# A change to a kernel

A Trainium2 kernel in raw Bass. Each change is traced through the code before it is run; then its result is given, and at the end why.

## The inputs

From the reference program:

~~~python
kernel_name = 'mk_metaformer_d1_conv_nchw384_r4_fc019b'
~~~

The reference program's inputs, by name, type and shape:

~~~text
x: float32 [1, 96, 48, 48]
L0_conv_w_qkv: float32 [288, 96]
L0_conv_b_qkv: float32 [288]
L0_conv_w_dw: float32 [288, 1, 3, 3]
L0_conv_b_dw: float32 [288]
L0_conv_w_proj: float32 [96, 96]
L0_conv_b_proj: float32 [96]
L0_conv_temperature: float32 [8, 1, 1]
L0_conv_a1: float32 [1]
L0_conv_a2: float32 [1]
L0_conv_a3: float32 [1]
L0_conv_a4: float32 [1]
L0_ffn_gate_w: float32 [96, 4]
L0_ffn_gate_b: float32 [4]
L0_ffn_w1: float32 [4, 96, 384]
L0_ffn_b1: float32 [4, 384]
L0_ffn_w2: float32 [4, 384, 96]
L0_ffn_b2: float32 [4, 96]
~~~

## The kernel

This version passes the check below. Parts that the changes do not touch are left out, as marked.

~~~python
import concourse.bass as bass
from concourse import mybir
from contextlib import ExitStack
F32 = mybir.dt.float32
F32R = mybir.dt.float32r
BF16 = mybir.dt.bfloat16
I32 = mybir.dt.int32
ALU = mybir.AluOpType
ACT = mybir.ActivationFunctionType
AX = mybir.AxisListType
C = 96
IMG = 48
TOK = IMG * IMG
POOL = IMG // 2
PIX = POOL * POOL
PAD = POOL + 2
HEADS = 8
DH = C // HEADS
KEEP = (DH // 2, DH * 2 // 3, DH * 3 // 4, DH * 4 // 5)
E = 4
HID = 4 * C
HT = HID // 128
NH = E * HT
CH = 384
NCH = TOK // CH
TPC = CH // 128
NT = TOK // 128
# ... lines 28 to 34 stand in the diff
HP = PIX // 2
P_QKV = 0
# ... lines 37 to 43 stand in the diff
P_B2 = P_A + 4
P_END = P_B2 + E
K_ID = 0
K_BLK = K_ID + 128
# ... lines 48 to 55 stand in the diff
        def sb(name, shape, dt=F32):
            return ctx.enter_context(nc.sbuf_tensor(name, shape, dt))
        def sem(name):
            return ctx.enter_context(nc.semaphore(name))
        psum = ctx.enter_context(nc.psum_tensor("psum", [128, 8 * BANK], F32))
        def bank(b, rows=C, cols=BANK, at=0):
            return psum[0:rows, b * BANK + at:b * BANK + at + cols]
        xs = sb("xs", [C, TOK])
        pars = sb("pars", [C + 1, P_END])
        cst = sb("cst", [128, K_END])
        ident = cst[:, K_ID:K_ID + 128]
        ident_b = sb("ident_b", [128, 128], BF16)
        sel_b = sb("sel_b", [128, E * C], BF16)
        sels = sb("sels", [3 * E, E * C])
        gate_r = sb("gate_r", [C + 1, 2 * E], F32R)
        w1s = sb("w1s", [C + 1, E * HID])
        w1_hi = sb("w1_hi", [C + 1, E * HID], F32R)
        w1_lo = sb("w1_lo", [C + 1, E * HID], F32R)
        w2s = sb("w2s", [128, NH * C])
        w2_hi = sb("w2_hi", [128, NH * C], F32R)
        w2_lo = sb("w2_lo", [128, NH * C], F32R)
        xT = sb("xT", [128, NT * C])
# ... lines 78 to 100 stand in the diff
        sc_blk = sb("sc_blk", [C, C])
        sc = sb("sc", [C, DH])
        nmax = sb("nmax", [C, 1])
        ex = sb("ex", [C, DH])
        above = sb("above", [C, DH * DH])
        equal = sb("equal", [C, DH * DH])
        rank = sb("rank", [C, DH])
# ... lines 108 to 113 stand in the diff
        go = sb("go", [C, PIX])
        pr = sb("pr", [C, PIX])
        g8 = sb("g8", [128, NT * 2 * E])
        vprod = sb("vprod", [C, 2 * PIX])
        gs = sb("gs", [128, NT * E])
        gm = sb("gm", [128, NT])
        ge = sb("ge", [128, NT * E])
# ... lines 121 to 123 left out
        gparts = sb("gparts", [128, NT * 3 * E], BF16)
        gateT = sb("gateT", [128, TOK], BF16)
        gb = sb("gb", [C, 2 * CH])
        hf = sb("hf", [128, 2 * 2 * CH])
        h_hi = sb("h_hi", [128, HB * 2 * CH], F32R)
        h_lo = sb("h_lo", [128, HB * 2 * CH], F32R)
        yg = sb("yg", [C, 2 * CH])
        x_in = sem("x_in")
        xt_in = [sem(f"xt_in{i}") for i in range(2)]
# ... lines 133 to 149 stand in the diff
        kconv_done, k_ready = sem("kconv_done"), sem("k_ready")
        qtap_done, qconv_done = sem("qtap_done"), sem("qconv_done")
        vprod_done, v_ready = sem("vprod_done"), sem("v_ready")
        ssq_done, rnorm_done = sem("ssq_done"), sem("rnorm_done")
        qkT_done, qkT_copied = sem("qkT_done"), sem("qkT_copied")
        rk_spread, score_done = sem("rk_spread"), sem("score_done")
# ... lines 156 to 163 stand in the diff
        l1_done, gelu_done, h_split, l2_done = sem("l1_done"), sem("gelu_done"), sem("h_split"), sem("l2_done")
        gb_done, gb_copied, y_gated, acc_done = sem("gb_done"), sem("gb_copied"), sem("y_gated"), sem("acc_done")
        out_done = sem("out_done")
        block = ctx.enter_context(nc.Block())
        def padded(g):
            return pooled[:, g * PAD * PAD:(g + 1) * PAD * PAD].rearrange("p (a b) -> p a b", b=PAD)
        def tap(g, t, r0=0, rows=POOL):
            dy, dx = divmod(t, 3)
# ... lines 172 to 177 stand in the diff
        def _(sp):
            hw = NT // 2 * C
            sp.dma_start(xT[:, 0:hw], xt[:, 0:hw]).then_inc(xt_in[0], 16)
            sp.dma_start(pars[:, :], par).then_inc(par_in, 16)
            sp.dma_start(w1s[0:C, :].rearrange("p (e h) -> p e h", e=E),
                         w1.rearrange("e d h -> d e h")).then_inc(w1_in, 16)
            sp.dma_start(w1s[C:C + 1, :], b1).then_inc(w1_in, 16)
            sp.dma_start(w2s[:, :].rearrange("p (j d) -> p j d", d=C),
                         w2.rearrange("e (t p) d -> p (e t) d", p=128)).then_inc(w2_in, 16)
            with sp.Fori(0, NCH) as c:
                sp.wait_ge(acc_done, c * E + E)
                sp.dma_start(out[:, bass.ds(c * CH, CH)], cols(xs, c)).then_inc(out_done, 16)
# ... lines 190 to 230 stand in the diff
                    if e:
                        pool.wait_ge(acc_done, c * E + e)
                    pool.tensor_tensor(cols(xs, c), cols(xs, c), cols(yg, e % 2), ALU.add).then_inc(acc_done, 1)
        @block.scalar
        def _(act):
            hw = NT // 2 * C
            act.dma_start(cst[:, :], const).then_inc(cst_in, 16)
            act.dma_start(xT[:, hw:], xt[:, hw:]).then_inc(xt_in[1], 16)
            act.dma_start(sels[:, :], sel).then_inc(sel_in, 16)
            act.dma_start(xs[:, :], x).then_inc(x_in, 16)
# ... lines 241 to 252 stand in the diff
                                   bias=pars[0:C, P_BDW + 2:P_BDW + 3]).then_inc(vprod_done, 1)
                else:
                    if t >= 3:
# ... lines 256 to 283 stand in the diff
                act.wait_ge(av_done, b + 1)
                act.activation(go[:, b * HP:(b + 1) * HP], bank(6 + b, cols=HP), ACT.Gelu).then_inc(gelu_o, 1)
            for b in range(2):
# ... lines 287 to 306 stand in the diff
                    if not (first and p < 2):
                        act.wait_ge(h_split, 2 * (c * NPAIR + p - 1))
                    act.activation(cols(hf, p % 2, 2 * CH).rearrange("p (j n) -> p j n", n=CH),
# ... lines 310 to 316 stand in the diff
                            act.activation(gateT[0:3 * E, b * 768:(b + 1) * 768],
# ... lines 318 to 324 stand in the diff
            with act.Fori(1, NCH) as c:
                chunk(c)
            for q in range(NPAIR - LAG, NPAIR):
                gates(NCH - 1, q)
        @block.vector
        def _(dve):
            chain = [0]
            def link(ins):
# ... lines 333 to 345 stand in the diff
                    z = slice(half * NT // 2, (half + 1) * NT // 2)
                    for k in tiles:
                        ready(k)
                        ins = dve.bn_stats(stats[:, k * 6:(k + 1) * 6], src(k))
                    link(ins)
                    for k in tiles:
                        ins = dve.bn_aggr(mv[:, 2 * k:2 * k + 2], stats[:, k * 6:(k + 1) * 6])
# ... lines 353 to 377 stand in the diff
                for b in range(2):
                    o = grid(qkc[:, b * HP:(b + 1) * HP])
                    i = tap(0, t, b * POOL // 2, POOL // 2)
                    if t == 0:
                        ins = dve.tensor_scalar(o, i, w, pars[0:C, P_BDW:P_BDW + 1], ALU.mult, ALU.add)
                    else:
                        dve.wait_ge(qtap_done, 2 * (t - 1) + b + 1)
                        ins = dve.scalar_tensor_tensor(o, i, w, o, ALU.mult, ALU.add)
# ... lines 386 to 392 stand in the diff
            link(dve.tensor_tensor(rk_blk[:, :], bank(1, cols=C), cst[0:C, K_BLK:K_BLK + C], ALU.mult))
            dve.wait_ge(score_done, 1)
            link(dve.scalar_tensor_tensor(sc_blk[:, :], bank(0, cols=C), rqt[:, 0:1], rk_blk[:, :], ALU.mult, ALU.mult))
            link(dve.tensor_reduce(sc[:, :], sc_blk[:, :].rearrange("p (h d) -> p d h", d=DH), AX.X, ALU.add))
            dve.tensor_reduce(nmax[:, :], sc[:, :], AX.X, ALU.max, negate=True).then_inc(nmax_done, 1)
# ... lines 398 to 404 left out
            link(dve.tensor_reduce(rank[:, :], sq3(above), AX.X, ALU.add))
            dve.wait_ge(exp_done, 1)
            for i, k in enumerate(KEEP):
                ins = dve.scalar_tensor_tensor(kept[:, i * DH:(i + 1) * DH], rank[:, :], float(k), ex[:, :],
                                               ALU.is_lt, ALU.mult, accum_out=ksum[:, i:i + 1])
# ... lines 410 to 419 stand in the diff
                              ALU.mult).then_inc(att_ready, 1)
# ... lines 421 to 447 stand in the diff
                link(dve.reciprocal(gm[:, :], gm[:, :]))
                link(dve.tensor_tensor(g3(gs), g3(ge), per_e(gm), ALU.mult))
                g4 = lambda t: t[:, :].rearrange("p (t i j) -> p t i j", i=E, j=E)
                gother = g3(gs).unsqueeze(2).broadcast_to([128, NT, E, E])
                gown = g3(gs).unsqueeze(3).broadcast_to([128, NT, E, E])
# ... lines 453 to 460 left out
                link(dve.tensor_scalar(gm[:, :], gm[:, :], 1e-9, None, ALU.add))
                link(dve.reciprocal(gm[:, :], gm[:, :]))
                link(dve.tensor_tensor(g3(gate), g3(gate), per_e(gm), ALU.mult))
                part = gparts[:, :].rearrange("p (t k e) -> p t k e", k=3, e=E)
                link(dve.tensor_copy(part[:, :, 0], g3(gate)))
# ... lines 466 to 481 stand in the diff
                    dve.wait_ge(gelu_done, n + 1)
                    if not (first and p < HB):
                        dve.wait_ge(l2_done, 2 * (n - HB + 1))
                    h = cols(hf, p % 2, 2 * CH)
                    hi, lo = cols(h_hi, p % HB, 2 * CH), cols(h_lo, p % HB, 2 * CH)
# ... lines 487 to 496 stand in the diff
            with dve.Fori(1, NCH) as c:
                chunk(c)
            for q in range(NPAIR - LAG, NPAIR):
# ... lines 500 to 534 stand in the diff
                    at = g * PIX + b * HP + t * C
                    ins = pe.transpose(bank(4 + 2 * g + b, cols=C, at=t * C), qkc[:, at:at + C], ident[0:C, 0:C])
                ins.then_inc(qkT_done, 1)
            pe.wait_ge(pool_done, 18)
# ... lines 539 to 555 stand in the diff
            pe.wait_ge(v_ready, 8)
            for b in range(2):
                pe.matmul(bank(6 + b, cols=HP), attT[:, :], vc[:, b * HP:(b + 1) * HP],
                          start=True, stop=True).then_inc(av_done, 1)
            for b in range(2):
# ... lines 561 to 634 stand in the diff
            for q in range(NPAIR - LAG, NPAIR):
                second_product(NCH - 1, q)
def _constants():
    import numpy as np
# ... lines 639 to 681 left out
~~~

## The check

Each version is built for the chip and then run in the instruction-level simulator with its race detector on. The run must end, and the outputs must be finite and agree with the reference within bounds. A version can fail by a data race, a semaphore race, a deadlock, NaN or inf, wrong values, a read of memory that it has not written, or a refusal by the build. The simulator fills memory that was never written with NaN and refuses most reads of bytes that still belong to an earlier tile.

## Change 1, to the kernel above

~~~diff
--- before.py
+++ after.py
@@ -28,7 +28,9 @@
 HALF = NCH // 2
 NPAIR = NH // 2
 LAG = 2
-GATE_STEP = 2
+IDLE = (0, 0, 0, 0, 0, 0, 0, 0)
+BY_SCALAR = (1, 4)
+QKV_BANKS = (0, 1, 2, 3, 6, 7)
 HB = 3
 BANK = 512
 TB = PIX // C
@@ -37,7 +39,8 @@
 P_PROJ = P_QKV + 3 * C
 P_GATE = P_PROJ + C
 P_DW = P_GATE + E
-P_BDW = P_DW + 27
+P_SPLIT = P_DW + 27
+P_BDW = P_SPLIT
 P_BPROJ = P_BDW + 3
 P_TEMP = P_BPROJ + 1
 P_A = P_TEMP + 1
@@ -48,8 +51,11 @@
 K_TRI = K_BLK + C
 K_TRIE = K_TRI + DH * DH
 K_END = K_TRIE + E * E
-def last_pair(e):
-    return (HT * e + HT - 1) // 2
+QKV_ORDER = [(g, c) for half in range(2) for g in (2, 1, 0) for c in range(half * HALF, (half + 1) * HALF)]
+def finished(q, first):
+    if first:
+        return {3: (0, 1), 4: (2,), 5: (3,)}.get(q, ())
+    return tuple(e for e in range(E) if (HT * e + HT - 1) // 2 == q)
 def build(nc, x, xt, par, b1, w1, w2, const, sel, out):
     ctx = ExitStack()
     with ctx:
@@ -78,23 +84,32 @@
         xnT = sb("xnT", [128, NT * C])
         stats = sb("stats", [128, NT * 6])
         mv = sb("mv", [128, NT * 2])
-        xn = sb("xn", [C + 1, TOK])
+        xn = sb("xn", [C, TOK])
         xn_hi = sb("xn_hi", [C + 1, TOK], F32R)
         xn_lo = sb("xn_lo", [C + 1, TOK], F32R)
         var = sb("var", [128, NT])
         seed = sb("seed", [128, NT])
         nhalf = sb("nhalf", [128, NT])
         newton = sb("newton", [128, NT])
+        newton2 = sb("newton2", [128, NT])
+        nmr = sb("nmr", [128, NT])
         pooled = sb("pooled", [C, 3 * PAD * PAD])
         qkc = sb("qkc", [C, 2 * PIX])
         qkT = sb("qkT", [C, 2 * PIX])
         vc = sb("vc", [C, PIX])
-        diag = sb("diag", [C, 9 * C])
+        par_hi = sb("par_hi", [C + 1, P_SPLIT], F32R)
+        par_lo = sb("par_lo", [C + 1, P_SPLIT], F32R)
+        diag_hi = sb("diag_hi", [C, 9 * C], F32R)
+        diag_lo = sb("diag_lo", [C, 9 * C], F32R)
+        kp_hi = sb("kp_hi", [C, PAD * PAD], F32R)
+        kp_lo = sb("kp_lo", [C, PAD * PAD], F32R)
+        idle_b = sb("idle_b", [128, BANK], BF16)
         sqj = sb("sqj", [C, PIX])
         ssq = sb("ssq", [C, 2])
         n2 = sb("n2", [C, 2])
         n2h = sb("n2h", [C, 2])
         n2t = sb("n2t", [C, 2])
+        n2u = sb("n2u", [C, 2])
         rnorm = sb("rnorm", [C, 2])
         rqt = sb("rqt", [C, 1])
         rk_blk = sb("rk_blk", [C, C])
@@ -108,6 +123,7 @@
         kept = sb("kept", [C, 4 * DH])
         ksum = sb("ksum", [C, 4])
         coef = sb("coef", [C, 4])
+        scaled = sb("scaled", [C, 4 * DH])
         att = sb("att", [C, DH])
         att_blk = sb("att_blk", [C, C])
         attT = sb("attT", [C, C])
@@ -133,17 +149,17 @@
         sel_in = sem("sel_in")
         par_in, cst_in, w1_in, w2_in = sem("par_in"), sem("cst_in"), sem("w1_in"), sem("w2_in")
         ones_set = sem("ones_set")
-        rows_set = sem("rows_set")
+        idle_set = sem("idle_set")
+        par_split = sem("par_split")
+        kp_split = sem("kp_split")
         lastrow_set = sem("lastrow_set")
         ident_set = sem("ident_set")
         diag_set = sem("diag_set")
         sel_set = sem("sel_set")
         w_split = sem("w_split")
         dve_chain = sem("dve_chain")
-        act_chain = sem("act_chain")
-        pool_chain = sem("pool_chain")
         ln = [{n: sem(f"ln{i}_{n}") for n in
-               ("stats", "normed", "turned", "xn")} for i in range(2)]
+               ("rstd", "by_vector", "by_scalar", "turned", "hi", "lo")} for i in range(2)]
         x2T_done = sem("x2T_done")
         gate_split = sem("gate_split")
         qkv_done, pool_done = sem("qkv_done"), sem("pool_done")
@@ -156,8 +172,7 @@
         nmax_done, exp_done = sem("nmax_done"), sem("exp_done")
         att_ready, attT_done, attT_copied = sem("att_ready"), sem("attT_done"), sem("attT_copied")
         av_done, gelu_o, proj_done, proj_ready = sem("av_done"), sem("gelu_o"), sem("proj_done"), sem("proj_ready")
-        x2_ready = sem("x2_ready")
-        split_hi, split_lo = sem("split_hi"), sem("split_lo")
+        x2_ready = [sem("x2_ready_vector"), sem("x2_ready_gpsimd")]
         gscore_done, gscore_copied, gsub_done, gexp_done, gparts_done = (
             sem("gscore_done"), sem("gscore_copied"), sem("gsub_done"), sem("gexp_done"), sem("gparts_done"))
         gT_done, gT_copied = sem("gT_done"), sem("gT_copied")
@@ -172,6 +187,15 @@
             return padded(g)[:, r0 + dy:r0 + dy + rows, dx:dx + POOL]
         def grid(ap):
             return ap.rearrange("p (a b) -> p a b", b=POOL)
+        def turn_bank(i, c):
+            return c % 2 if i == 1 and c < HALF else 4 + c % 2
+        def tap_of(t, ap, b):
+            dy, dx = divmod(t, 3)
+            r = b * POOL // 2 + dy
+            return ap[:, :].rearrange("p (a b) -> p a b", b=PAD)[:, r:r + POOL // 2, dx:dx + POOL]
+        def x2_views(b, y):
+            xv = xs[:, b * TOK // 2:(b + 1) * TOK // 2].rearrange("p (a y b x) -> p y a b x", y=2, b=POOL, x=2)
+            return xv[:, y], grid(pr[:, b * HP:(b + 1) * HP]).unsqueeze(3).broadcast_to([C, POOL // 2, POOL, 2])
         def cols(ap, c, n=CH):
             return ap[:, bass.ds(c * n, n)]
         @block.sync
@@ -190,41 +214,58 @@
             sp.wait_ge(out_done, 16 * NCH)
         @block.gpsimd
         def _(pool):
-            chain = [0]
-            def link(ins):
-                chain[0] += 1
-                ins.then_inc(pool_chain, 1)
-                pool.wait_ge(pool_chain, chain[0])
+            def low(dst, src, hi, done):
+                return pool.tensor_tensor(dst, src, hi.bitcast(F32), ALU.subtract).then_inc(done, 1)
             pool.memset(pooled[:, :], 0.0).then_inc(ones_set, 1)
-            pool.memset(gateT[:, :].bitcast(F32), 0.0).then_inc(ones_set, 1)
-            pool.wait_ge(par_in, 16)
-            pool.wait_ge(cst_in, 16)
-            for t in range(9):
-                pool.tensor_scalar(diag[:, t * C:(t + 1) * C], ident[0:C, 0:C],
-                                   pars[0:C, P_DW + 9 + t:P_DW + 10 + t], None, ALU.mult).then_inc(diag_set, 1)
-            pool.memset(sel_b[:, :].bitcast(F32), 0.0).then_inc(sel_set, 1)
-            pool.wait_ge(sel_set, 1)
-            pool.wait_ge(sel_in, 16)
-            pool.tensor_copy(sel_b[0:3 * E, :], sels[:, :]).then_inc(sel_set, 1)
-            pool.wait_ge(sel_set, 2)
-            pool.wait_ge(gate_split, 1)
-            pool.tensor_tensor(gate_r[:, E:2 * E], pars[:, P_GATE:P_GATE + E], gate_r[:, 0:E].bitcast(F32),
-                               ALU.subtract).then_inc(gate_split, 1)
-            pool.wait_ge(gate_split, 2)
+            pool.wait_ge(ones_set, 1)
             pool.memset(xn_hi[C:C + 1, :].bitcast(F32), 1.0).then_inc(lastrow_set, 1)
             pool.memset(xn_lo[C:C + 1, :].bitcast(F32), 0.0).then_inc(lastrow_set, 1)
             pool.wait_ge(lastrow_set, 2)
+            pool.wait_ge(par_in, 16)
+            pool.wait_ge(par_split, 1)
+            low(par_lo[:, :], pars[:, 0:P_SPLIT], par_hi[:, :], par_split)
+            pool.wait_ge(par_split, 2)
+            pool.wait_ge(cst_in, 16)
+            for c in range(NCH):
+                pool.wait_ge(ln[0]["hi"], c + 1)
+                low(cols(xn_lo, c)[0:C], cols(xn, c), cols(xn_hi, c)[0:C], ln[0]["lo"])
+                for t in range(3 * c, 3 * c + 3):
+                    src, dst = ((par_hi, diag_hi), (par_lo, diag_lo))[t // 9]
+                    w = P_DW + 9 + t % 9
+                    pool.tensor_scalar(dst[:, t % 9 * C:(t % 9 + 1) * C], ident[0:C, 0:C],
+                                       src[0:C, w:w + 1].bitcast(F32), None, ALU.mult).then_inc(diag_set, 1)
+            pool.wait_ge(kp_split, 1)
+            low(kp_lo[:, :], pooled[:, PAD * PAD:2 * PAD * PAD], kp_hi[:, :], kp_split)
             for t in range(1, 9):
                 pool.wait_ge(vprod_done, t + 1)
                 if t >= 2:
                     pool.wait_ge(v_ready, t - 1)
                 pool.tensor_tensor(vc[:, :], vc[:, :], vprod[:, (t % 2) * PIX:(t % 2 + 1) * PIX],
                                    ALU.add).then_inc(v_ready, 1)
-            pool.wait_ge(v_ready, 8)
             pool.wait_ge(w_split, 2)
-            pool.tensor_tensor(w1_lo[:, :], w1s[:, :], w1_hi[:, :].bitcast(F32), ALU.subtract).then_inc(w_split, 1)
-            pool.tensor_tensor(w2_lo[:, :], w2s[:, :], w2_hi[:, :].bitcast(F32), ALU.subtract).then_inc(w_split, 1)
+            low(w1_lo[:, :], w1s[:, :], w1_hi[:, :], w_split)
+            pool.wait_ge(w_split, 3)
+            low(w2_lo[:, :], w2s[:, :], w2_hi[:, :], w_split)
             pool.wait_ge(w_split, 4)
+            pool.wait_ge(gate_split, 1)
+            low(gate_r[:, E:2 * E], pars[:, P_GATE:P_GATE + E], gate_r[:, 0:E], gate_split)
+            pool.wait_ge(gate_split, 2)
+            pool.wait_ge(x_in, 16)
+            pool.wait_ge(proj_ready, 2)
+            for y in range(2):
+                xv, pv = x2_views(1, y)
+                pool.tensor_tensor(xv, xv, pv, ALU.add).then_inc(x2_ready[1], 1)
+            for c in range(NCH):
+                pool.wait_ge(ln[1]["hi"], c + 1)
+                low(cols(xn_lo, c)[0:C], cols(xn, c), cols(xn_hi, c)[0:C], ln[1]["lo"])
+            pool.wait_ge(ln[1]["lo"], NCH)
+            pool.memset(gateT[:, :].bitcast(F32), 0.0).then_inc(ones_set, 1)
+            pool.memset(sel_b[:, :].bitcast(F32), 0.0).then_inc(sel_set, 1)
+            pool.wait_ge(sel_set, 1)
+            pool.wait_ge(ones_set, 2)
+            pool.wait_ge(sel_in, 16)
+            pool.tensor_copy(sel_b[0:3 * E, :], sels[:, :]).then_inc(sel_set, 1)
+            pool.wait_ge(sel_set, 2)
             for c in range(NCH):
                 for e in range(E):
                     pool.wait_ge(y_gated, c * E + e + 1)
@@ -241,12 +282,26 @@
             act.wait_ge(cst_in, 16)
             act.activation(ident_b[:, :], ident, ACT.Copy).then_inc(ident_set, 1)
             act.wait_ge(par_in, 16)
+            act.activation(par_hi[:, :], pars[:, 0:P_SPLIT], ACT.Copy).then_inc(par_split, 1)
             act.activation(gate_r[:, 0:E], pars[:, P_GATE:P_GATE + E], ACT.Copy).then_inc(gate_split, 1)
-            for c in range(NCH):
-                act.wait_ge(ln[0]["turned"], c + 1)
-                act.activation(cols(xn, c)[0:C], bank(4 + c % 2, cols=CH), ACT.Copy).then_inc(ln[0]["xn"], 1)
-            act.wait_ge(pool_done, 6)
-            for t in range(9):
+            def normalise(i, c, src):
+                act.wait_ge(ln[i]["rstd"], c // HALF + 1)
+                for k in range(c * TPC, (c + 1) * TPC):
+                    act.activation(xnT[:, k * C:(k + 1) * C], src(k), ACT.Identity, scale=seed[:, k:k + 1],
+                                   bias=nmr[:, k:k + 1]).then_inc(ln[i]["by_scalar"], 1)
+            def take(i, c):
+                act.wait_ge(ln[i]["turned"], c + 1)
+                act.activation(cols(xn_hi, c)[0:C], bank(turn_bank(i, c), cols=CH), ACT.Copy)
+                act.activation(cols(xn, c), bank(turn_bank(i, c), cols=CH), ACT.Copy).then_inc(ln[i]["hi"], 1)
+            for half in range(2):
+                normalise(0, BY_SCALAR[half], lambda k: xT[:, k * C:(k + 1) * C])
+                for c in range(half * HALF, (half + 1) * HALF):
+                    take(0, c)
+            act.wait_ge(w1_in, 32)
+            act.activation(w1_hi[:, :], w1s[:, :], ACT.Copy).then_inc(w_split, 1)
+            act.wait_ge(w2_in, 16)
+            act.activation(w2_hi[:, :], w2s[:, :], ACT.Copy).then_inc(w_split, 1)
+            def v_product(t):
                 w = pars[0:C, P_DW + 18 + t:P_DW + 19 + t]
                 if t == 0:
                     act.activation(grid(vc[:, :]), tap(2, t), ACT.Identity, scale=w,
@@ -256,28 +311,29 @@
                         act.wait_ge(v_ready, t - 2)
                     act.activation(grid(vprod[:, (t % 2) * PIX:(t % 2 + 1) * PIX]), tap(2, t), ACT.Copy,
                                    scale=w).then_inc(vprod_done, 1)
-                if t == 2:
-                    act.wait_ge(w1_in, 32)
-                    act.activation(w1_hi[:, :], w1s[:, :], ACT.Copy).then_inc(w_split, 1)
-                if t == 4:
-                    act.wait_ge(w2_in, 16)
-                    act.activation(w2_hi[:, :], w2s[:, :], ACT.Copy).then_inc(w_split, 1)
+            act.wait_ge(pool_done, 12)
+            v_product(0)
+            v_product(1)
+            act.wait_ge(pool_done, 15)
+            act.activation(kp_hi[:, :], pooled[:, PAD * PAD:2 * PAD * PAD], ACT.Copy).then_inc(kp_split, 1)
+            for t in range(2, 7):
+                v_product(t)
             for b in range(2):
                 act.wait_ge(kconv_done, b + 1)
                 act.activation(qkc[:, PIX + b * HP:PIX + (b + 1) * HP], bank(2 + b, cols=HP), ACT.Identity,
                                bias=pars[0:C, P_BDW + 1:P_BDW + 2]).then_inc(k_ready, 1)
             act.wait_ge(k_ready, 2)
             act.activation(sqj[:, :], qkc[:, PIX:], ACT.Square, accum_out=ssq[:, 1:2]).then_inc(ssq_done, 1)
-            for b in range(2):
-                act.wait_ge(qkT_done, b + 1)
-                act.activation(qkT[:, PIX + b * HP:PIX + (b + 1) * HP], bank(6 + b, cols=HP),
-                               ACT.Copy).then_inc(qkT_copied, 1)
+            act.wait_ge(ssq_done, 1)
             act.wait_ge(qconv_done, 2)
-            act.wait_ge(ssq_done, 1)
             act.activation(sqj[:, :], qkc[:, 0:PIX], ACT.Square, accum_out=ssq[:, 0:1]).then_inc(ssq_done, 1)
-            for b in range(2):
-                act.wait_ge(qkT_done, b + 3)
-                act.activation(qkT[:, b * HP:(b + 1) * HP], bank(4 + b, cols=HP), ACT.Copy).then_inc(qkT_copied, 1)
+            for g in (1, 0):
+                for b in range(2):
+                    act.wait_ge(qkT_done, 2 * (1 - g) + b + 1)
+                    act.activation(qkT[:, g * PIX + b * HP:g * PIX + (b + 1) * HP],
+                                   bank(4 + 2 * g + b, cols=HP), ACT.Copy).then_inc(qkT_copied, 1)
+            v_product(7)
+            v_product(8)
             act.wait_ge(nmax_done, 1)
             act.activation(ex[:, :], sc[:, :], ACT.Exp, bias=nmax[:, 0:1]).then_inc(exp_done, 1)
             for b in range(2):
@@ -287,20 +343,17 @@
                 act.wait_ge(proj_done, b + 1)
                 act.activation(pr[:, b * HP:(b + 1) * HP], bank(b, cols=HP), ACT.Identity,
                                bias=pars[0:C, P_BPROJ:P_BPROJ + 1]).then_inc(proj_ready, 1)
-            for c in range(NCH):
-                act.wait_ge(ln[1]["turned"], c + 1)
-                act.activation(cols(xn_hi, c)[0:C], bank(c % 2, cols=CH), ACT.Copy).then_inc(split_hi, 1)
-            act.wait_ge(gscore_done, 1)
-            act.activation(g8[:, :], bank(4, 128, NT * 2 * E), ACT.Copy).then_inc(gscore_copied, 1)
-            act.wait_ge(gsub_done, 1)
-            act.activation(ge[:, :], gs[:, :], ACT.Exp).then_inc(gexp_done, 1)
-            def gates(c, q):
-                for e in range(E):
-                    if last_pair(e) == q:
-                        act.wait_ge(gb_done, c * E + e + 1)
-                        if not (isinstance(c, int) and c == 0 and e < 2):
-                            act.wait_ge(y_gated, c * E + e - 1)
-                        act.activation(cols(gb, e % 2), bank(6 + e % 2, cols=CH), ACT.Copy).then_inc(gb_copied, 1)
+            x2_tile = lambda k: bank(2 + k // TPC, 128, C, at=k % TPC * C)
+            normalise(1, BY_SCALAR[0], x2_tile)
+            for c in range(HALF):
+                take(1, c)
+            normalise(1, BY_SCALAR[1], x2_tile)
+            def gates(c, q, first=False):
+                for e in finished(q, first):
+                    act.wait_ge(gb_done, c * E + e + 1)
+                    if not (first and e < 2):
+                        act.wait_ge(y_gated, c * E + e - 1)
+                    act.activation(cols(gb, e % 2), bank(6 + e % 2, cols=CH), ACT.Copy).then_inc(gb_copied, 1)
             def chunk(c, first=False):
                 for p in range(NPAIR):
                     act.wait_ge(l1_done, c * NPAIR + p + 1)
@@ -310,7 +363,16 @@
                                    psum[:, (p % 2) * 2 * BANK:(p % 2 + 1) * 2 * BANK]
                                    .rearrange("p (j n) -> p j n", n=BANK)[:, :, 0:CH],
                                    ACT.Gelu).then_inc(gelu_done, 1)
-                    if first and p == GATE_STEP:
+                    if first and p == 0:
+                        for d in range(HALF, NCH):
+                            take(1, d)
+                    if first and p == 2:
+                        act.wait_ge(gscore_done, 1)
+                        act.activation(g8[:, :], bank(7, 128, NT * 2 * E), ACT.Copy).then_inc(gscore_copied, 1)
+                    if first and p == 3:
+                        act.wait_ge(gsub_done, 1)
+                        act.activation(ge[:, :], gs[:, :], ACT.Exp).then_inc(gexp_done, 1)
+                    if first and p == 4:
                         act.wait_ge(ones_set, 2)
                         for b in range(3):
                             act.wait_ge(gT_done, b + 1)
@@ -318,7 +380,7 @@
                                            psum[0:3 * E, (6 + b % 2) * BANK:(6 + b % 2) * BANK + 384].bitcast(BF16),
                                            ACT.Copy).then_inc(gT_copied, 1)
                     if p >= LAG:
-                        gates(c, p - LAG)
+                        gates(c, p - LAG, first)
                     elif not first:
                         gates(c - 1, p - LAG + NPAIR)
             chunk(0, True)
@@ -333,13 +395,18 @@
                 chain[0] += 1
                 ins.then_inc(dve_chain, 1)
                 dve.wait_ge(dve_chain, chain[0])
-            def rsqrt(y, v, nh, t):
+            def rsqrt(y, v, nh, t, u):
+                dve.tensor_scalar(nh, v, -0.5, None, ALU.mult)
                 link(dve.tensor_scalar(y.bitcast(I32), v.bitcast(I32), -0.5, 1597463007.0, ALU.mult, ALU.add))
-                link(dve.tensor_scalar(nh, v, -0.5, None, ALU.mult))
-                for _ in range(3):
-                    link(dve.tensor_tensor(t, y, y, ALU.mult))
-                    link(dve.tensor_tensor(t, t, nh, ALU.mult))
-                    link(dve.scalar_tensor_tensor(y, t, 1.5, y, ALU.add, ALU.mult))
+                link(dve.tensor_tensor(t, y, y, ALU.mult))
+                link(dve.tensor_tensor(t, t, nh, ALU.mult))
+                dve.scalar_tensor_tensor(y, t, 1.5, y, ALU.add, ALU.mult)
+                link(dve.scalar_tensor_tensor(u, t, 1.5, t, ALU.add, ALU.mult))
+                link(dve.scalar_tensor_tensor(t, t, 1.5, u, ALU.add, ALU.mult))
+                link(dve.scalar_tensor_tensor(y, t, 1.5, y, ALU.add, ALU.mult))
+                link(dve.tensor_tensor(t, y, y, ALU.mult))
+                link(dve.tensor_tensor(t, t, nh, ALU.mult))
+                return dve.scalar_tensor_tensor(y, t, 1.5, y, ALU.add, ALU.mult)
             def ln_vector(i, eps, src, ready):
                 for half in range(2):
                     tiles = range(half * NT // 2, (half + 1) * NT // 2)
@@ -353,25 +420,24 @@
                     link(ins)
                     link(dve.tensor_scalar(var[:, z], mv[:, :].rearrange("p (t k) -> p t k", k=2)[:, z, 1], eps,
                                            None, ALU.add))
-                    rsqrt(seed[:, z], var[:, z], nhalf[:, z], newton[:, z])
+                    link(rsqrt(seed[:, z], var[:, z], nhalf[:, z], newton[:, z], newton2[:, z]))
+                    dve.scalar_tensor_tensor(nmr[:, z], mv[:, :].rearrange("p (t k) -> p t k", k=2)[:, z, 0], -1.0,
+                                             seed[:, z], ALU.mult, ALU.mult).then_inc(ln[i]["rstd"], 1)
                     for k in tiles:
-                        dve.tensor_scalar(xnT[:, k * C:(k + 1) * C], src(k), mv[:, 2 * k:2 * k + 1],
-                                          seed[:, k:k + 1], ALU.subtract, ALU.mult).then_inc(ln[i]["normed"], 1)
+                        if k // TPC not in BY_SCALAR:
+                            dve.tensor_scalar(xnT[:, k * C:(k + 1) * C], src(k), mv[:, 2 * k:2 * k + 1],
+                                              seed[:, k:k + 1], ALU.subtract, ALU.mult).then_inc(ln[i]["by_vector"], 1)
             def x_arrives(k):
                 if k % (NT // 2) == 0:
                     dve.wait_ge(xt_in[k // (NT // 2)], 16)
-            dve.memset(xn[C:C + 1, :], 1.0).then_inc(rows_set, 1)
+            dve.memset(idle_b[:, :].bitcast(F32), 0.0).then_inc(idle_set, 1)
             ln_vector(0, 1e-6, lambda k: xT[:, k * C:(k + 1) * C], x_arrives)
-            n = 0
             dve.wait_ge(ones_set, 1)
-            for g in (2, 1, 0):
-                for c in range(NCH):
-                    dve.wait_ge(qkv_done, n + 1)
-                    src = bank((6, 7, 0, 1)[n % 4], cols=CH).rearrange(
-                        "p (a y b x) -> p a b y x", y=2, b=POOL, x=2)
-                    dve.tensor_reduce(padded(g)[:, 1 + 4 * c:5 + 4 * c, 1:1 + POOL], src, AX.XY,
-                                      ALU.max).then_inc(pool_done, 1)
-                    n += 1
+            for n, (g, c) in enumerate(QKV_ORDER):
+                dve.wait_ge(qkv_done, n + 1)
+                src = bank(QKV_BANKS[n % 6], cols=CH).rearrange("p (a y b x) -> p a b y x", y=2, b=POOL, x=2)
+                dve.tensor_reduce(padded(g)[:, 1 + 4 * c:5 + 4 * c, 1:1 + POOL], src, AX.XY,
+                                  ALU.max).then_inc(pool_done, 1)
             dve.wait_ge(pool_done, 18)
             for t in range(9):
                 w = pars[0:C, P_DW + t:P_DW + t + 1]
@@ -386,7 +452,7 @@
                     ins.then_inc(qtap_done if t < 8 else qconv_done, 1)
             dve.wait_ge(ssq_done, 2)
             link(dve.tensor_scalar(n2[:, :], ssq[:, :], 1e-24, None, ALU.max))
-            rsqrt(rnorm[:, :], n2[:, :], n2h[:, :], n2t[:, :])
+            link(rsqrt(rnorm[:, :], n2[:, :], n2h[:, :], n2t[:, :], n2u[:, :]))
             dve.tensor_tensor(rqt[:, :], rnorm[:, 0:1], pars[0:C, P_TEMP:P_TEMP + 1], ALU.mult).then_inc(rnorm_done, 1)
             dve.wait_ge(rnorm_done, 1)
             dve.wait_ge(rk_spread, 1)
@@ -410,10 +476,10 @@
             link(ins)
             link(dve.reciprocal(coef[:, :], ksum[:, :]))
             link(dve.tensor_tensor(coef[:, :], coef[:, :], pars[0:C, P_A:P_A + 4], ALU.mult))
-            link(dve.tensor_scalar(att[:, :], kept[:, 0:DH], coef[:, 0:1], None, ALU.mult))
-            for i in range(1, 4):
-                link(dve.scalar_tensor_tensor(att[:, :], kept[:, i * DH:(i + 1) * DH], coef[:, i:i + 1], att[:, :],
-                                              ALU.mult, ALU.add))
+            by_k = lambda t: t[:, :].rearrange("p (k d) -> p k d", d=DH)
+            link(dve.tensor_tensor(by_k(scaled), by_k(kept), coef[:, :].unsqueeze(2).broadcast_to([C, 4, DH]),
+                                   ALU.mult))
+            link(dve.tensor_reduce(att[:, :], scaled[:, :].rearrange("p (k d) -> p d k", d=DH), AX.X, ALU.add))
             dve.tensor_tensor(att_blk[:, :].rearrange("p (h d) -> p h d", d=DH),
                               att[:, :].unsqueeze(1).broadcast_to([C, HEADS, DH]),
                               cst[0:C, K_BLK:K_BLK + C].rearrange("p (h d) -> p h d", d=DH),
@@ -421,27 +487,22 @@
             dve.wait_ge(attT_done, 1)
             dve.tensor_copy(attT[:, :], bank(4, cols=C)).then_inc(attT_copied, 1)
             dve.wait_ge(x_in, 16)
-            for b in range(2):
-                dve.wait_ge(proj_ready, b + 1)
-                xv = xs[:, b * TOK // 2:(b + 1) * TOK // 2].rearrange("p (a y b x) -> p y a b x", y=2, b=POOL, x=2)
-                pv = grid(pr[:, b * HP:(b + 1) * HP]).unsqueeze(3).broadcast_to([C, POOL // 2, POOL, 2])
-                for y in range(2):
-                    dve.tensor_tensor(xv[:, y], xv[:, y], pv, ALU.add).then_inc(x2_ready, 1)
+            dve.wait_ge(proj_ready, 1)
+            for y in range(2):
+                xv, pv = x2_views(0, y)
+                dve.tensor_tensor(xv, xv, pv, ALU.add).then_inc(x2_ready[0], 1)
             def x2_arrives(k):
                 if k % TPC == 0:
                     dve.wait_ge(x2T_done, k // TPC + 1)
             ln_vector(1, 1e-5, lambda k: bank(2 + k // TPC, 128, C, at=k % TPC * C), x2_arrives)
-            for c in range(NCH):
-                dve.wait_ge(split_hi, c + 1)
-                dve.tensor_tensor(cols(xn_lo, c)[0:C], bank(c % 2, cols=CH), cols(xn_hi, c)[0:C].bitcast(F32),
-                                  ALU.subtract).then_inc(split_lo, 1)
             g3 = lambda t: t[:, :].rearrange("p (t e) -> p t e", e=E)
             per_e = lambda t: t[:, :].unsqueeze(2).broadcast_to([128, NT, E])
             g8v = g8[:, :].rearrange("p (t k e) -> p t k e", k=2, e=E)
-            dve.wait_ge(gscore_copied, 1)
-            link(dve.tensor_tensor(g3(gs), g8v[:, :, 0], g8v[:, :, 1], ALU.add))
-            link(dve.tensor_reduce(gm[:, :], g3(gs), AX.X, ALU.max))
-            dve.tensor_tensor(g3(gs), g3(gs), per_e(gm), ALU.subtract).then_inc(gsub_done, 1)
+            def score_steps():
+                dve.wait_ge(gscore_copied, 1)
+                link(dve.tensor_tensor(g3(gs), g8v[:, :, 0], g8v[:, :, 1], ALU.add))
+                link(dve.tensor_reduce(gm[:, :], g3(gs), AX.X, ALU.max))
+                dve.tensor_tensor(g3(gs), g3(gs), per_e(gm), ALU.subtract).then_inc(gsub_done, 1)
             def gate_steps():
                 dve.wait_ge(gexp_done, 1)
                 link(dve.tensor_reduce(gm[:, :], g3(ge), AX.X, ALU.add))
@@ -466,16 +527,15 @@
                 link(dve.tensor_tensor(g3(gs), g3(gate), part[:, :, 0], ALU.subtract))
                 link(dve.tensor_copy(part[:, :, 1], g3(gs)))
                 dve.tensor_tensor(part[:, :, 2], g3(gs), part[:, :, 1], ALU.subtract).then_inc(gparts_done, 1)
-            def outputs(c, q):
-                for e in range(E):
-                    if last_pair(e) == q:
-                        dve.wait_ge(l2_done, c * NH + (e + 1) * HT)
-                        dve.wait_ge(gb_copied, c * E + e + 1)
-                        if not (isinstance(c, int) and c == 0 and e < 2):
-                            dve.wait_ge(acc_done, c * E + e - 1)
-                        dve.scalar_tensor_tensor(cols(yg, e % 2), bank(4 + e % 2, cols=CH),
-                                                 pars[0:C, P_B2 + e:P_B2 + e + 1], cols(gb, e % 2),
-                                                 ALU.add, ALU.mult).then_inc(y_gated, 1)
+            def outputs(c, q, first=False):
+                for e in finished(q, first):
+                    dve.wait_ge(l2_done, c * NH + (e + 1) * HT)
+                    dve.wait_ge(gb_copied, c * E + e + 1)
+                    if not (first and e < 2):
+                        dve.wait_ge(acc_done, c * E + e - 1)
+                    dve.scalar_tensor_tensor(cols(yg, e % 2), bank(4 + e % 2, cols=CH),
+                                             pars[0:C, P_B2 + e:P_B2 + e + 1], cols(gb, e % 2),
+                                             ALU.add, ALU.mult).then_inc(y_gated, 1)
             def chunk(c, first=False):
                 for p in range(NPAIR):
                     n = c * NPAIR + p
@@ -487,10 +547,12 @@
                     dve.tensor_copy(hi, h).then_inc(h_split, 1)
                     dve.wait_ge(h_split, 2 * n + 1)
                     dve.tensor_tensor(lo, h, hi.bitcast(F32), ALU.subtract).then_inc(h_split, 1)
-                    if first and p == 1:
+                    if first and p == 2:
+                        score_steps()
+                    if first and p == 3:
                         gate_steps()
                     if p >= LAG:
-                        outputs(c, p - LAG)
+                        outputs(c, p - LAG, first)
                     elif not first:
                         outputs(c - 1, p - LAG + NPAIR)
             chunk(0, True)
@@ -500,35 +562,56 @@
                 outputs(NCH - 1, q)
         @block.tensor
         def _(pe):
-            def turn_back(i, banks, read):
-                for c in range(NCH):
-                    if c >= 2:
-                        pe.wait_ge(read, c - 1)
-                    for t in range(TPC):
-                        k = c * TPC + t
-                        pe.wait_ge(ln[i]["normed"], k + 1)
-                        ins = pe.transpose(bank(banks[c % 2], cols=128, at=t * 128), xnT[:, k * C:(k + 1) * C], ident)
-                    ins.then_inc(ln[i]["turned"], 1)
+            def idle(n, b):
+                for _ in range(n):
+                    pe.matmul(bank(b, 128), idle_b[:, 0:128], idle_b[:, :], start=True, stop=True)
+            def turn_back(i, c):
+                if c >= 2:
+                    pe.wait_ge(ln[i]["hi"], c - 1)
+                which = "by_scalar" if c in BY_SCALAR else "by_vector"
+                before = sum((d in BY_SCALAR) == (c in BY_SCALAR) for d in range(c)) * TPC
+                if i == 1 and c == HALF:
+                    pe.wait_ge(ln[i][which], before + TPC)
+                for t in range(TPC):
+                    k = c * TPC + t
+                    pe.wait_ge(ln[i][which], before + t + 1)
+                    ins = pe.transpose(bank(turn_bank(i, c), cols=128, at=t * 128), xnT[:, k * C:(k + 1) * C], ident)
+                ins.then_inc(ln[i]["turned"], 1)
+            def three(o, w_hi, w_lo, m_hi, m_lo, start=True, stop=True):
+                pe.matmul(o, w_hi, m_hi, start=start, stop=False)
+                pe.matmul(o, w_lo, m_hi, start=False, stop=False)
+                return pe.matmul(o, w_hi, m_lo, start=False, stop=stop)
+            pe.wait_ge(idle_set, 1)
+            idle(IDLE[0], 3)
             pe.wait_ge(cst_in, 16)
-            turn_back(0, (4, 5), ln[0]["xn"])
-            pe.wait_ge(par_in, 16)
-            pe.wait_ge(rows_set, 1)
-            n = 0
-            for g in (2, 1, 0):
-                for c in range(NCH):
-                    if n < NCH:
-                        pe.wait_ge(ln[0]["xn"], c + 1)
-                    if n >= 4:
-                        pe.wait_ge(pool_done, n - 3)
-                    pe.matmul(bank((6, 7, 0, 1)[n % 4], cols=CH), pars[:, P_QKV + g * C:P_QKV + (g + 1) * C],
-                              cols(xn, c), start=True, stop=True).then_inc(qkv_done, 1)
-                    n += 1
-            pe.wait_ge(pool_done, 12)
-            pe.wait_ge(diag_set, 9)
+            for n, (g, c) in enumerate(QKV_ORDER):
+                if n % 9 == 0:
+                    for d in range(c, c + HALF):
+                        turn_back(0, d)
+                        if n == 0:
+                            idle(IDLE[1], 3)
+                    pe.wait_ge(par_split, 2)
+                    pe.wait_ge(lastrow_set, 2)
+                if g == 2:
+                    pe.wait_ge(ln[0]["lo"], c + 1)
+                if n >= 6:
+                    pe.wait_ge(pool_done, n - 5)
+                w = slice(P_QKV + g * C, P_QKV + (g + 1) * C)
+                three(bank(QKV_BANKS[n % 6], cols=CH), par_hi[:, w], par_lo[:, w], cols(xn_hi, c),
+                      cols(xn_lo, c)).then_inc(qkv_done, 1)
+            pe.wait_ge(pool_done, 16)
+            pe.wait_ge(diag_set, 18)
+            pe.wait_ge(kp_split, 1)
             for b in range(2):
                 for t in range(9):
-                    ins = pe.matmul(bank(2 + b, cols=HP), diag[:, t * C:(t + 1) * C],
-                                    tap(1, t, b * POOL // 2, POOL // 2), start=(t == 0), stop=(t == 8))
+                    d = slice(t * C, (t + 1) * C)
+                    pe.matmul(bank(2 + b, cols=HP), diag_hi[:, d], tap_of(t, kp_hi, b), start=(t == 0), stop=False)
+                    pe.matmul(bank(2 + b, cols=HP), diag_lo[:, d], tap_of(t, kp_hi, b), start=False, stop=False)
+            pe.wait_ge(kp_split, 2)
+            for b in range(2):
+                for t in range(9):
+                    ins = pe.matmul(bank(2 + b, cols=HP), diag_hi[:, t * C:(t + 1) * C], tap_of(t, kp_lo, b),
+                                    start=False, stop=(t == 8))
                 ins.then_inc(kconv_done, 1)
             def turn(g, b):
                 for t in range(TB // 2):
@@ -539,17 +622,21 @@
             for b in range(2):
                 pe.wait_ge(k_ready, b + 1)
                 turn(1, b)
+            idle(IDLE[2], 1)
             for b in range(2):
                 pe.wait_ge(qconv_done, b + 1)
                 turn(0, b)
+            idle(IDLE[3], 1)
             pe.wait_ge(qkT_copied, 4)
             for j in range(TB):
                 ins = pe.matmul(bank(0, cols=C), qkT[:, j * C:(j + 1) * C], qkT[:, PIX + j * C:PIX + (j + 1) * C],
                                 start=(j == 0), stop=(j == TB - 1))
             ins.then_inc(score_done, 1)
+            idle(IDLE[7], 5)
             pe.wait_ge(rnorm_done, 1)
             pe.matmul(bank(1, cols=C), rnorm[:, 1:2].broadcast_to([C, C]), ident[0:C, 0:C],
                       start=True, stop=True).then_inc(rk_spread, 1)
+            idle(IDLE[4], 5)
             pe.wait_ge(att_ready, 1)
             pe.transpose(bank(4, cols=C), att_blk[:, :], ident[0:C, 0:C]).then_inc(attT_done, 1)
             pe.wait_ge(attT_copied, 1)
@@ -561,74 +648,82 @@
                 pe.wait_ge(gelu_o, b + 1)
                 pe.matmul(bank(b, cols=HP), pars[0:C, P_PROJ:P_PROJ + C], go[:, b * HP:(b + 1) * HP],
                           start=True, stop=True).then_inc(proj_done, 1)
+            idle(IDLE[5], 2)
             for c in range(NCH):
-                pe.wait_ge(x2_ready, 2 * (c // HALF + 1))
+                pe.wait_ge(x2_ready[c // HALF], 2)
                 for t in range(TPC):
                     k = c * TPC + t
                     ins = pe.transpose(bank(2 + c, 128, C, at=t * C), xs[:, k * 128:(k + 1) * 128], ident[0:C, 0:C])
                 ins.then_inc(x2T_done, 1)
-            turn_back(1, (0, 1), split_lo)
-            pe.wait_ge(split_lo, NCH)
-            pe.wait_ge(lastrow_set, 2)
-            pe.wait_ge(gate_split, 2)
-            for k in range(NT):
-                w = slice(k * 128, (k + 1) * 128)
-                pe.matmul(bank(4, 128, 2 * E, at=k * 2 * E), xn_hi[:, w], gate_r[:, :], start=True, stop=False,
-                          skip_group_check=True)
-                ins = pe.matmul(bank(4, 128, E, at=k * 2 * E), xn_lo[:, w], gate_r[:, 0:E], start=False, stop=True,
-                                skip_group_check=True)
-            ins.then_inc(gscore_done, 1)
+            idle(IDLE[6], 0)
+            for c in range(HALF):
+                turn_back(1, c)
+            def gate_scores():
+                pe.wait_ge(ln[1]["lo"], NCH)
+                pe.wait_ge(gate_split, 2)
+                for k in range(NT):
+                    w = slice(k * 128, (k + 1) * 128)
+                    pe.matmul(bank(7, 128, 2 * E, at=k * 2 * E), xn_hi[:, w], gate_r[:, :], start=True, stop=False,
+                              skip_group_check=True)
+                    ins = pe.matmul(bank(7, 128, E, at=k * 2 * E), xn_lo[:, w], gate_r[:, 0:E], start=False,
+                                    stop=True, skip_group_check=True)
+                ins.then_inc(gscore_done, 1)
+            def turn_gates():
+                pe.wait_ge(gparts_done, 1)
+                pe.wait_ge(sel_set, 2)
+                for b in range(3):
+                    if b == 2:
+                        pe.wait_ge(gT_copied, 1)
+                    dst = psum[0:3 * E, (6 + b % 2) * BANK:(6 + b % 2) * BANK + 384].bitcast(BF16)
+                    for t in range(6):
+                        k = b * 6 + t
+                        ins = pe.transpose(dst[:, t * 128:(t + 1) * 128],
+                                           gparts[:, k * 3 * E:(k + 1) * 3 * E], ident_b[:, :])
+                    ins.then_inc(gT_done, 1)
+            pe.wait_ge(ln[1]["hi"], HALF)
+            pe.wait_ge(ln[1]["lo"], 1)
             pe.wait_ge(w_split, 4)
             def first_product(c, p):
                 for j in (2 * p, 2 * p + 1):
-                    o = bank(2 * (p % 2) + j % 2, 128, CH)
                     w = slice(j * 128, (j + 1) * 128)
-                    pe.matmul(o, w1_hi[:, w], cols(xn_hi, c), start=True, stop=False)
-                    pe.matmul(o, w1_hi[:, w], cols(xn_lo, c), start=False, stop=False)
-                    ins = pe.matmul(o, w1_lo[:, w], cols(xn_hi, c), start=False, stop=True)
+                    ins = three(bank(2 * (p % 2) + j % 2, 128, CH), w1_hi[:, w], w1_lo[:, w], cols(xn_hi, c),
+                                cols(xn_lo, c))
                 ins.then_inc(l1_done, 1)
-            def second_product(c, q):
-                for e in range(E):
-                    if last_pair(e) == q:
-                        if not (isinstance(c, int) and c == 0 and e < 2):
-                            pe.wait_ge(gb_copied, c * E + e - 1)
-                        pe.matmul(bank(6 + e % 2, cols=CH), sel_b[:, e * C:(e + 1) * C], cols(gateT, c),
-                                  start=True, stop=True).then_inc(gb_done, 1)
+            def second_product(c, q, first=False):
+                for e in finished(q, first):
+                    if not (first and e < 2):
+                        pe.wait_ge(gb_copied, c * E + e - 1)
+                    pe.matmul(bank(6 + e % 2, cols=CH), sel_b[:, e * C:(e + 1) * C], cols(gateT, c),
+                              start=True, stop=True).then_inc(gb_done, 1)
                 pe.wait_ge(h_split, 2 * (c * NPAIR + q + 1))
                 for j in (2 * q, 2 * q + 1):
                     e, t = divmod(j, HT)
-                    if t == 0 and not (isinstance(c, int) and c == 0 and e < 2):
+                    if t == 0 and not (first and e < 2):
                         pe.wait_ge(y_gated, c * E + e - 1)
                     o = bank(4 + e % 2, cols=CH)
                     w = slice(j * C, (j + 1) * C)
                     at = (q % HB) * 2 * CH + (j % 2) * CH
-                    pe.matmul(o, w2_hi[:, w], h_hi[:, at:at + CH], start=(t == 0), stop=False)
-                    pe.matmul(o, w2_hi[:, w], h_lo[:, at:at + CH], start=False, stop=False)
-                    ins = pe.matmul(o, w2_lo[:, w], h_hi[:, at:at + CH], start=False, stop=(t == HT - 1))
+                    ins = three(o, w2_hi[:, w], w2_lo[:, w], h_hi[:, at:at + CH], h_lo[:, at:at + CH],
+                                start=(t == 0), stop=(t == HT - 1))
                     ins.then_inc(l2_done, 1)
             def chunk(c, first=False):
                 for p in range(NPAIR):
                     if not (first and p < 2):
                         pe.wait_ge(gelu_done, c * NPAIR + p - 1)
                     first_product(c, p)
+                    if first and p == 1:
+                        for d in range(HALF, NCH):
+                            turn_back(1, d)
+                        pe.wait_ge(ln[1]["hi"], NCH)
                     if p >= LAG:
-                        second_product(c, p - LAG)
+                        second_product(c, p - LAG, first)
                     elif not first:
                         second_product(c - 1, p - LAG + NPAIR)
-                    if first and p == GATE_STEP:
-                        pe.wait_ge(gparts_done, 1)
-                        for b in range(3):
-                            if b == 2:
-                                pe.wait_ge(gT_copied, 1)
-                            dst = psum[0:3 * E, (6 + b % 2) * BANK:(6 + b % 2) * BANK + 384].bitcast(BF16)
-                            for t in range(6):
-                                k = b * 6 + t
-                                ins = pe.transpose(dst[:, t * 128:(t + 1) * 128],
-                                                   gparts[:, k * 3 * E:(k + 1) * 3 * E], ident_b[:, :])
-                            ins.then_inc(gT_done, 1)
+                    if first and p == 2:
+                        gate_scores()
+                    if first and p == 4:
+                        turn_gates()
                         pe.wait_ge(gT_copied, 3)
-            pe.wait_ge(sel_set, 2)
-            pe.wait_ge(gsub_done, 1)
             chunk(0, True)
             with pe.Fori(1, NCH) as c:
                 chunk(c)
~~~

### Trace

1. The diff in order.
 - Constants: `GATE_STEP` and `last_pair` go; `IDLE` (all 0), `BY_SCALAR=(1,4)`, `QKV_BANKS`, `QKV_ORDER`, `finished`, `P_SPLIT` come.
 - Buffers: `xn` loses its ones row; `par_hi/lo`, `diag_hi/lo`, `kp_hi/lo`, `idle_b`, `nmr`, `newton2`, `n2u`, `scaled` come.
 - Semaphores: `rows_set`, `split_hi/lo` and the chains of two engines go; `par_split`, `kp_split`, `idle_set`, per-LN `rstd/by_vector/by_scalar/hi/lo`, and a pair `x2_ready` come.
 - GpSimd: low halves, diagonals, half of the x2 add, late memsets.
 - Scalar: part of the normalisation, `take`, v products moved, gates interleaved.
 - Vector: new `rsqrt`, `nmr`, pooling order, attention sum, score steps inside chunk 0.
 - Tensor: split qkv and k conv, two-part second LN, gate score in bank 7.

2. Sizes: C=96, TOK=2304, NCH=6, HALF=3, TPC=3, NT=18, HT=3, NPAIR=6. The growth is par 3320 bytes, diag 3456, kp 5408, idle 1024 and small vectors, about 14 KB per partition; the buffers sum to roughly 180 KB, below the usable size.

3. `rsqrt`: with t = -0.5·v·y², y1 = y(t+1.5), and the next t is t(t+1.5)². `u=(t+1.5)*t`, then `t=(t+1.5)*u` gives exactly that. Is the unlinked `y` write read too soon? Two linked instructions follow on the Vector queue, which the Trainium skill calls strict FIFO, before `y` is read. `nh` likewise has a linked instruction behind it. Three Newton steps remain.

4. First LN. Scalar waits `rstd >= c//HALF+1`: 1 for chunk 1, 2 for chunk 4. The increment sits on the `nmr` write, after linked `seed`. Identity with scale rstd and bias -mean·rstd equals the subtraction form. xT arrival is covered through Vector's `xt_in` waits. Tensor counts: c=0 by_vector 1..3, c=1 by_scalar 1..3, c=2 by_vector 4..6, c=3 7..9, c=4 by_scalar 4..6, c=5 by_vector 10..12. These match 12 and 6 increments.

5. `take` makes two copies from the bank and increments `hi` only on the second. Could GpSimd read `xn_hi` early? Scalar is strict FIFO by the skill, so the second's completion follows the first. Banks 4/5 are reused for c>=2 behind `hi >= c-1`.

6. Qkv: n=0 turns chunks 0..2, n=9 (g=2,c=3) turns 3..5. `g == 2` waits `lo >= c+1`; g=1 and 0 follow on the same queue. Bank of n=6 waits pool_done 1, n=17 waits 12, which is reduction 11 on the same bank. Who writes row 96? `lastrow_set` 2 is waited; `par_split` 2 covers both weight halves. The bias meets 1 in hi and 0 in lo.

7. K conv: banks 2 and 3 were last used at n=14 and 15; `pool_done >= 16` covers both reads. `kp_hi` waits pool_done 15, which is the last g=1 piece (n=12..14); the v taps wait 12 (n=9..11). Diagonals: t=0..17 over six trips, t//9 choosing hi then lo, 18 increments, waited as 18. Each bank keeps one group open, start only at t=0 of the hi pass, so the separate lo pass accumulates. The two open groups sit in different banks.

8. V products: Scalar does 0..6, the k and q work, then 7 and 8. Pool waits `vprod_done >= t+1`; Scalar waits `v_ready >= t-2` for slot reuse. Does the K path need v_ready? kp_lo comes before Pool's v loop, and `v_ready 8` is only waited by Tensor after the attention transposes. No cycle.

9. The x2 add: Vector takes columns 0..1151 after proj_ready 1, Pool 1152..2303 after proj_ready 2 and x_in. The views equal the former ones. Tensor waits the matching `x2_ready` for c//3 at 2. Pool's earlier waits (`w_split`, `gate_split`) are met by early Scalar work.

10. Second LN banks. x2T fills banks 2..7 for c=0..5. Turns 0..2 use banks 0,1,0; turns 3..5 use 5,4,5. Does turn 3 overwrite bank 5 while Vector still normalises chunk 3 out of it? The added `if i == 1 and c == HALF` waits by_vector 9, all of chunk 3, so it closes; chunk 2's bank 4 is covered by the same count. Turn 4 waits the by_scalar reads of bank 6. Turn 5 waits `hi >= 4`, the read of chunk 3 from bank 5, and by_vector 12, so bank 7 is free too.

11. First product pair 0 writes banks 0 and 1 after `hi >= 3`. Pair 1 writes banks 2 and 3, whose reads were ended by by_vector 3 and by_scalar 3. Can turns 3..5 deadlock? Scalar takes them after gelu 0, which needs only l1_done 1, already issued. `hi >= 6` then frees banks 4 and 5 before second_product(0,0) writes bank 4.

12. Gates in chunk 0. Tensor p=2: gate scores in bank 7 after `lo >= 6`. Scalar p=2 copies after gscore_done; Vector p=2 subtracts; Scalar p=3 exponentiates; Vector p=3 finishes parts; Tensor p=4 turns them into banks 6,7,6, waiting gT_copied 1; Scalar p=4 copies. Each wait is fed by an earlier or equal trip. Vector p=3 needs l2_done 2, from Tensor p=2 before its gate scores. The late memsets of `gateT` and `sel_b` are covered by ones_set 2 at Scalar and sel_set 2 at Tensor, and Pool reaches them right after its sixth low.

13. `finished(3, True)` is (0,1). Tensor p=5 issues gb for e=0,1 into banks 6,7 after gT_copied 3, then j=6 (e=2) waits y_gated 1. Is that met? Vector p=5 needs gelu_done 6 and l2_done 6 (pairs 0..2, complete), then e=0 needs l2_done 3 and gb_copied 1. Scalar p=5 supplies it after l1_done 6. y_gated rises, Tensor goes on. Trips q=4 and q=5 fall in the next chunk with e=2 and 3, the same as the unfirst table.

14. Overwrites: LN two's `xn`, `xn_lo`, `xnT`, `seed` follow Tensor's later `x2T_done` or `turned`, after `lo` 6 was seen. `scaled` is summed over k into `att`, the same sum as the former chain. Mixed-engine semaphores (`w_split`, `par_split`, `kp_split`, `gate_split`) have Pool add only after waiting Scalar's increments.

15. Values: hi·hi, lo·hi and hi·lo leave only the lo·lo term; a near tie in the ranks or gates is the residual numerical risk. The riskiest new access is turn 3 into bank 5, closed by `pe.wait_ge(ln[i][which], before + TPC)`. No fault was found; the forecast is a pass.

Verdict before the run: it passes the check (chance of passing: 85 in 100).

### Result

The version passed the check.

## Why change 1 passed

A near version failed with a data race:

~~~text
RaceCondition: Single-core race (core 0)
READ(sel_b) without proper synchronization with prior op WRITE(sel_b) which is Pool instruction #55, but this READ is only synchronized with Pool instructions through #54.
Prior Instruction I-170 :  PL Memset out=[dt.float32@sel_b_set:[[192, 128], [1, 192]]] mode=Const constant=0  update:S[sel_set]++1
Current Instruction I-1432 :  PE Matmult out=[dt.float32@psum_set+3072:[[4096, 96], [1, 384]]] in=[dt.bfloat16@gateT_set:[[2304, 128], [1, 384]], dt.bfloat16@sel_b_set:[[384, 128], [1, 96]]] start_tensor_calc=True stop_tensor_calc=True tile_size=(128, 128) tile_position=(0, 0)  update:S[gb_done]++1
~~~

From that version to this one:

~~~diff
--- before.py
+++ after.py
@@ -671,4 +671,5 @@
             def turn_gates():
                 pe.wait_ge(gparts_done, 1)
+                pe.wait_ge(sel_set, 2)
                 for b in range(3):
                     if b == 2:
~~~

The weak place is `sel_b`. Before the change its memset and copy ran early on GpSimd, and Tensor waited `pe.wait_ge(sel_set, 2)` just before `chunk(0, True)`. The change moves both writes behind the sixth `ln[1]["lo"]` and removes that wait. What keeps the order is the same wait in `turn_gates`, which runs under `if first and p == 4:`, before `second_product` first reads `sel_b` at p=5.

The near version lacks only that line. Its message names the memset of `sel_b`, Pool #55 (I-170), against Matmult I-1432. That matmul reads `sel_b` and `gateT` from column 0 and writes offset 3072, which is 6·512, bank 6: the gate broadcast for e=0 of chunk 0.

Tensor was ordered only through #54, by the code the `gateT` memset just before. That one is covered indirectly: Scalar waits `ones_set` 2, and Tensor waits `gT_copied` 3. In the near version nothing carries the `sel_b` memset, or the copy after it, to Tensor before that read. The deciding rule, from the message, is that a read must be synchronized with a prior write to its bytes; the skill overview likewise says engines synchronize only through semaphores. The passing run settles nothing about the chip.

The trace in hindsight. The deciding step was step 12: the late memsets "are covered by ones_set 2 at Scalar and sel_set 2 at Tensor", exactly the wait whose absence fails the near version. Step 12 did not spell out that the wait comes at p=4 and the first read at p=5, though step 13 places that read at p=5. Step 15 put the greatest risk at turn 3 into bank 5; the pass agrees with its closing wait, but a version without that wait was not run. The result also settles, for the simulator, the numerical doubt about near ties.

To carry over. When a buffer's initialisation is moved later on one engine and the reader's wait is moved with it, check that the wait still precedes the first read; a sibling buffer's wait chain, here `gateT` through Scalar, covers only Pool writes up to its own increment.
